# A change to a kernel

A Trainium2 kernel in raw Bass. Each change is traced through the code before it is run; then its result is given, and at the end why.

## The inputs

From the reference program:

~~~python
kernel_name = 'mk_perceiver_d1_seqx_r8_f3d151'
~~~

The reference program's inputs, by name, type and shape:

~~~text
x: float32 [32, 32, 256]
ctx_512: float32 [32, 257, 64]
L0_xattn_Wq: float32 [2048, 256]
L0_xattn_w_kc_q: float32 [16, 128, 192]
L0_xattn_w_kc_kv: float32 [16, 128, 64]
L0_xattn_W_qr: float32 [16, 192, 64]
L0_xattn_W_kr: float32 [16, 64, 64]
L0_xattn_Wo: float32 [256, 2048]
L0_attn_wq_codes: float32 [256, 2048]
L0_attn_wq_scales: float32 [8, 2048]
L0_attn_bq: float32 [2048]
L0_attn_wk_codes: float32 [256, 2048]
L0_attn_wk_scales: float32 [8, 2048]
L0_attn_bk: float32 [2048]
L0_attn_wv_codes: float32 [256, 2048]
L0_attn_wv_scales: float32 [8, 2048]
L0_attn_bv: float32 [2048]
L0_attn_wo_codes: float32 [2048, 256]
L0_attn_wo_scales: float32 [64, 256]
L0_attn_bo: float32 [256]
L0_ffn_router_weight: float32 [64, 256]
L0_ffn_gate_up_proj: float32 [64, 256, 192]
L0_ffn_down_proj: float32 [64, 96, 256]
~~~

## The kernel

This version passes the check below. Parts that the changes do not touch are left out, as marked.

~~~python
import concourse.bass as bass
from concourse import mybir
from contextlib import ExitStack
B, S, D = 32, 32, 256
NL, DC, DQ, R = 257, 64, 192, 64
H, HD = 16, 128
F = H * HD
E, I, TOPK, CAP = 64, 96, 8, 128
P = 128
T = B * S // P
BT = P // S
DCH = D // P
HP = H // 2
ROWS = BT * H * S // P
RB = ROWS // BT
QC = DQ // 2
GH = 4
GROUPS = H // GH
NOSLOT = E * CAP
ROW = D + E + 1
YROWS = (T + 1) * P
NY = 4
FC = 2
XS = ["kt1", "kt2", "cT0", "kt3", "cT1", "cT2", "hT", "qa", "qb", "cT3", "kt0", "out"]
XSPLIT = ["kt1", "kt2", "kt3", "qa", "qb", "kt0"]
XNEXT = ("hT", "qa", "qb", "kt0")
X_AT = {2: ["kt1"], 6: ["kt2"], 7: ["cT0"], 10: ["kt3"], 11: ["cT1"], 15: ["cT2", "hT"], 16: ["qa"], 18: ["qb"],
        19: ["cT3", "kt0"], 20: ["out"]}
SS = ["wo", "hT", "q0", "q1", "q2", "q3", "k0", "rT", "k1", "k2", "log", "k3", "sc", "v0", "pos", "v1", "v2", "v3",
      "pv0", "pv1", "pv2", "pv3"]
BEFORE = ("wo", "rT", "log", "pos")
BEHIND = {0: ["wo0"], 1: ["wo1"], 2: ["wo2"], 3: ["hT", "wo3"], 4: ["q0"], 5: ["q1"], 6: ["q2", "q3"], 7: ["k0", "rT"],
          8: ["k1", "k2", "log"], 9: ["k3"], 10: ["sc"], 11: ["v0", "pos"], 12: ["v1"], 13: ["v2"], 14: ["v3"],
          15: ["pv0"], 16: ["pv1"], 17: ["pv2"], 18: ["pv3"]}
WS = 16.0
STEPS = ROWS + 5
PARTS = 16
FOLD_PARTS = (0, 0, 2, 3)
PART0 = [sum(FOLD_PARTS[:g]) for g in range(GROUPS + 1)]
TILE_PARTS = dict(zip((0, 2, 3, 5, 6, 8, 9, 11, 12, 14, 15), range(PART0[GROUPS], PARTS)))
NPB = 6
BUFFER = [u % 3 for u in range(PART0[GROUPS])]
BUFFER += [(PART0[GROUPS] % 3 + n) % NPB for n in range(PARTS - PART0[GROUPS])]
NEWTON = 3
NLINKS = 6 + 2 * NEWTON
XLINKS = 2 * BT
SLINKS = NLINKS + 4
RLINKS = NLINKS + 12
NB = 8
FREE = 1
def build(nc, x, ctx_in, Wq, kcq, kckv, Wqr, Wkr, Wo_x, codes, scales, bq, bk, bv, bo, rw, gup, dnp,
          rope_cos, rope_sin, out):
    f32, bf16, f16, u32 = mybir.dt.float32, mybir.dt.bfloat16, mybir.dt.float16, mybir.dt.uint32
    ALU, ACT, AX = mybir.AluOpType, mybir.ActivationFunctionType, mybir.AxisListType
    ctx = ExitStack()
    with ctx:
        def sb(name, shape, dt=f32):
            return ctx.enter_context(nc.sbuf_tensor(name, shape, dt))
        def sem(name):
            return ctx.enter_context(nc.semaphore(name))
        bank = [ctx.enter_context(nc.psum_tensor(f"bank{n}", [P, 512], f32)) for n in range(8)]
        XE = nc.dram_tensor("expert_rows", [E * CAP, ROW], f32, kind="Internal").ap()
        Y = [nc.dram_tensor(f"expert_sums{n}", [YROWS, D], f32, kind="Internal").ap() for n in range(NY)]
        ident = sb("ident", [P, P])
        before = sb("before", [P, P], bf16)
# ... lines 66 to 70 left out
        X = sb("X", [P, T, D])
        M = sb("M", [P, DCH, H * DC])
        N = sb("N", [P, HP, D])
# ... lines 74 to 83 left out
        C = sb("C", [P, BT, 3, DC])
        Ct = sb("Ct", [P, BT, 3, DC])
        Cr = sb("Cr", [P, BT, 3, 2, DC])
        KTh = sb("KTh", [P, 2, NL + 1], f16)
        KTl = sb("KTl", [P, 2, NL + 1], f16)
        h1 = sb("h1", [P, D])
        h1T = sb("h1T", [P, DCH, P])
        qspace = sb("qspace", [P, BT * HP * S])
        q2 = [qspace[:, n * (BT * HP * S // 2):(n + 1) * (BT * HP * S // 2)].bitcast(f16).rearrange("p (b c s) -> p b c s", b=BT, c=HP)
              for n in range(2)]
        pr = sb("pr", [P, 2 * RB, NL])
        pT = sb("pT", [P, 2, 2, P])
        nmax = sb("nmax", [P, 2 * RB])
        rsum = sb("rsum", [P, 2 * RB])
        rinv = sb("rinv", [P, 2 * RB])
        On = sb("On", [P, 2, RB, DC])
        cT = sb("cT", [P, HP, P])
        st1 = sb("st1", [P, 6])
        mv1 = sb("mv1", [P, 2])
        st0 = sb("st0", [P, T, 6])
        mv0 = sb("mv0", [P, T, 2])
# ... lines 105 to 107 left out
        SPACE = 4 * 2048 + 2 * 256 + 2 * 512 + 2 * 512
        space = sb("space", [P, SPACE])
        at = [0]
        def cut(n, parts=P):
            a = at[0]
            at[0] += n
            assert at[0] <= SPACE
            return space[0:parts, a:a + n]
# ... lines 116 to 131 left out
        V = cut(F)
# ... lines 133 to 182 left out
        ew_in = [sem(f"expert_weights_in{n}") for n in range(NB)]
        xe_in = [sem(f"expert_rows_in{n}") for n in range(NB)]
        ye_out = [sem(f"expert_out{n}") for n in range(4)]
        sums_in = [sem(f"sums_in{n}") for n in range(T // FC)]
        scat, h3_free, stored = sem("scattered"), sem("h3_free"), sem("stored")
        consts, iotas, zeroed, pool_link, rw_t, rwT_ready, ob_mm, ob_ready, w_done = (sem(n) for n in (
            "consts", "iotas", "zeroed", "pool_link", "router_transposed", "rwT_ready", "obias_summed",
            "obias_ready", "w_done"))
        w_mul, w_high, bv_split = sem("w_dequantised"), sem("w_high"), sem("bv_split")
        f_a, f_b, f_ta, f_td, f_g, f_gd, f_n, f_na, f_q, f_qd, f_m, f_md = (sem(n) for n in (
            "f_rope_transposed", "f_transposed", "f_act_copied", "f_dve_copied", "f_G", "f_G_copied", "f_N", "f_N_copied",
            "f_Q", "f_Q_copied", "f_M", "f_M_copied"))
        xf = [sem("x_filled0"), sem("x_filled1")]
        xd = [sem("x_drained0"), sem("x_drained1")]
        x_high = sem("x_high")
        x_link, r_link, n_link, sT_ready, h1_ready, rope_link, roped, scored, maxed, expd, transposed, pt_ready, summed, last_ready, on_ready = (
            sem(n) for n in ("x_link", "r_link", "n_link", "sT_ready", "h1_ready", "rope_link", "roped", "scored", "maxed", "expd", "transposed",
                             "pt_ready", "summed", "last_ready", "on_ready"))
        sf = [sem("s_filled0"), sem("s_filled1")]
        sd = [sem("s_drained0"), sem("s_drained1")]
        s_high, s_link, h2_ready, shifted, s_expd, diag_ready, h3_ready, top_ready, e_ready, mask_ready, slot_ready = (
            sem(n) for n in ("s_high", "s_link", "h2_ready", "shifted", "s_expd", "diag_ready", "h3_ready", "top_ready",
                             "e_ready", "mask_ready", "slot_ready"))
        e_t, e_tc, e_gu, e_silu, e_h, e_dn, e_ye = (sem(n) for n in (
            "e_transposed", "e_xT_ready", "e_gate_up", "e_silu", "e_hidden", "e_down", "e_out_ready"))
        y_link, y_ready = sem("y_link"), sem("y_ready")
        passed = sem("passed")
        def alone(e):
            e.sem_inc(passed, 1)
        block = ctx.enter_context(nc.Block())
        XBANK = (bank[4], bank[5])
        SBANK = (bank[6], bank[7])
        def xpos(name, i, more=1):
            n, i = XS.index(name), i if name in XNEXT else i + 1
            return n % 2, i * (len(XS) // 2) + n // 2 + more
        def spos(name, j, more=1):
            name = name[:2] if name[:2] == "wo" else name
            n = SS.index(name)
            if name in BEFORE:
                j = j + 1
            return n % 2, j * (len(SS) // 2) + n // 2 + more
        def high_count(name, i):
            return (i if name in XNEXT else i + 1) * len(XSPLIT) + XSPLIT.index(name) + 1
        def wait_pos(e, sems, pos):
            e.wait_ge(sems[pos[0]], pos[1] + (FREE if sems in (xd, sd) else 0))
        def part_of(w, u):
            return w[:, u // 2, 1024 * (u % 2):1024 * (u % 2) + 1024]
        def q_halves(name, parity, half, src):
            a = 4 * (name == "qb")
            dst = q2[parity][DC * half:DC * half + DC, :, a:a + 4, :].rearrange("p b c s -> p c b s")
            return dst, src[DC * parity:DC * parity + DC, :].rearrange("p (c b s) -> p c b s", c=4, b=BT)
        @block.sync
        def _(e):
            def load_fold_first(g):
                half = g % 2
# ... lines 238 to 257 left out
            def load_part(u):
                n = BUFFER[u]
                if n in BUFFER[:u]:
                    e.wait_ge(w_done, max(v for v in range(u) if BUFFER[v] == n) + 1)
                elif n >= 3:
                    e.wait_ge(f_m, GROUPS)
                w, c, o = u // 4, u % 4 // 2, 1024 * (u % 2)
                to, here = parts[n], w_in[n]
                if w < 3:
                    e.dma_start(to[:, 0], codes[w][c * P:(c + 1) * P, o:o + 1024]).then_inc(here, 16)
                    for q in range(4):
                        e.dma_start(to[32 * q:32 * q + 32, 1],
                                    scales[w][4 * c + q:4 * c + q + 1, o:o + 1024].to_broadcast([32, 1024])).then_inc(here, 16)
                else:
                    hs = slice(4 * (u % 4), 4 * (u % 4) + 4)
                    e.dma_start(to[:, 0].rearrange("p (h d) -> p h d", h=4),
                                codes[w].rearrange("(h p) d -> p h d", p=P)[:, hs]).then_inc(here, 16)
                    for q in range(4):
                        e.dma_start(to[32 * q:32 * q + 32, 1].rearrange("p (h d) -> p h d", h=4),
                                    scales[w].rearrange("(h q) d -> q h d", q=4)[q:q + 1, hs].to_broadcast([32, 4, D])
                                    ).then_inc(here, 16)
            def load_context(i):
                bs = bass.ds(i * BT, BT)
                for c in range(2):
                    e.dma_start(C[:, :, c, :], ctx_in[bs, c * P:(c + 1) * P, :].rearrange("b p d -> p b d")).then_inc(ctx_ld, 16)
                e.dma_start(C[:, :, 2, :], ctx_in[bs, 2 * P, :].unsqueeze(0).to_broadcast([P, BT, DC])).then_inc(ctx_ld, 16)
            load_fold_first(0)
            load_fold_rest(0)
# ... lines 286 to 289 left out
            e.dma_start(X[:, :, :], x.rearrange("(t p) d -> p t d", p=P)).then_inc(x_in, 16)
            load_part(0)
            load_fold_rest(2)
            load_fold_first(3)
            load_part(1)
            load_fold_rest(3)
            load_part(2)
            for u in range(3, 6):
                load_part(u)
            e.wait_ge(roped, 2 * BT)
            load_context(1)
            for u in range(6, PARTS):
                load_part(u)
            e.wait_ge(w_done, PARTS)
            def load_expert(ex, n):
                e.dma_start(gu[:, n], gup[bass.ds(ex, 1)].rearrange("o (c p) f -> p (o c) f", p=P)).then_inc(ew_in[n], 16)
                e.dma_start(dn[:, n], dnp[bass.ds(ex, 1)].rearrange("o i d -> i (o d)")).then_inc(ew_in[n], 16)
            def load_rows(ex, n):
                e.dma_start(xe[:, n], XE[bass.ds(ex * CAP, CAP), :]).then_inc(xe_in[n], 16)
            def blank(n):
                if n < E // 8:
                    e.dma_start(XE.rearrange("(e c) d -> c e d", c=CAP)[:, 8 * n:8 * n + 8],
                                h3[:, :].unsqueeze(1).to_broadcast([P, 8, ROW])).then_inc(zero_out, 16)
                else:
                    e.dma_start(Y[n - E // 8].rearrange("(a p) d -> p a d", p=P),
                                h3[:, 0:D].unsqueeze(1).to_broadcast([P, YROWS // P, D])).then_inc(zero_out, 16)
            for n in range(NB):
                load_expert(n, n)
            for i in range(2, T):
                e.wait_ge(roped, i * (2 * BT))
                load_context(i)
                if i == 2:
                    e.wait_ge(iotas, 2)
                    for n in range(E // 8 + NY):
                        blank(n)
            e.wait_ge(h3_free, T + FREE)
            for n in range(NB):
                load_rows(n, n)
            for j in range(1, E // NB):
# ... lines 329 to 344 left out
        def _(e):
            links = [0]
            def link(ins):
                links[0] += 1
                ins.then_inc(pool_link, 1)
                e.wait_ge(pool_link, links[0])
            link(e.memset(ident[:, :], 0.0))
            e.affine_select(out=ident[:, :], in_=ident[:, :], compare_op=ALU.not_equal, fill=1.0, base=0,
                            pattern=[[-1, P]], channel_multiplier=1).then_inc(consts, 1)
            link(e.memset(ones16[:, :], 1.0))
            e.affine_select(out=before[:, :], in_=ones16[:, :], compare_op=ALU.is_gt, fill=0.0, base=0,
                            pattern=[[1, P]], channel_multiplier=-1).then_inc(consts, 1)
            link(e.iota(iota_i[:, :], pattern=[[1, E]], base=0, channel_multiplier=0))
            link(e.tensor_copy(iota_e[:, :], iota_i[:, :]))
            e.tensor_scalar(slot0[:, :], iota_e[:, :], float(CAP), float(-NOSLOT), ALU.mult, ALU.add).then_inc(iotas, 1)
            link(e.iota(spare_i[:, :], pattern=[[0, 1]], base=B * S, channel_multiplier=1))
            link(e.memset(h3[:, 0:D + E], 0.0))
            e.tensor_copy(h3[:, D + E:ROW], spare_i[:, :]).then_inc(iotas, 1)
            e.wait_ge(tab_in, 16 * 2)
            def rope_products(i):
                if not isinstance(i, int) or i > 0:
                    e.wait_ge(roped, i * (2 * BT))
                e.wait_ge(ctx_ld, i * 48 + 48)
                half = DC // 2
                e.tensor_tensor(Ct[:, :, :, 0:half], C[:, :, :, half:DC],
                                sinT[:, :, 0:half].unsqueeze(1).to_broadcast([P, BT, 3, half]), ALU.mult).then_inc(rope_link, 1)
                e.tensor_tensor(Ct[:, :, :, half:DC], C[:, :, :, 0:half],
                                sinT[:, :, half:DC].unsqueeze(1).to_broadcast([P, BT, 3, half]), ALU.mult).then_inc(rope_link, 1)
                e.wait_ge(rope_link, i * 3 + 2)
                e.tensor_tensor(C[:, :, :, :], C[:, :, :, :],
                                cosT[:, :, :].unsqueeze(1).to_broadcast([P, BT, 3, DC]), ALU.mult).then_inc(rope_link, 1)
            def rope_sums(i, b):
                e.wait_ge(rope_link, i * 3 + 3)
                if not isinstance(i, int) or i > 0:
                    e.wait_ge(summed, i * ROWS + (RB * (b + 1) - ROWS))
                    e.wait_ge(last_ready, i * BT + (b + 1 - BT))
                for d in range(2):
                    e.tensor_tensor(Cr[:, b, :, d, :], C[:, b], Ct[:, b], ALU.add).then_inc(roped, 1)
            def last_rows(i, b):
                e.wait_ge(expd, i * ROWS + RB * (b + 1))
                e.wait_ge(roped, i * (2 * BT) + 2 * b + 2)
                wait_pos(e, xf, xpos(f"cT{(b - 2) % BT}", i if b >= 2 else i - 1))
                e.tensor_tensor(On[:, b % 2], Cr[:, b, 2, 0, :].unsqueeze(1).to_broadcast([P, RB, DC]),
                                pr[:, RB * (b % 2):RB * (b % 2) + RB, NL - 1:NL].to_broadcast([P, RB, DC]),
                                ALU.mult).then_inc(last_ready, 1)
            def scatter(j):
                e.wait_ge(slot_ready, j + 1)
                alone(e)
                for k in range(TOPK):
                    e.indirect_dma_start(XE[:, :], bass.IndirectOffsetOnAxis(ap=slot[:, k:k + 1], axis=0), h3[:, :], None,
                                         bounds_check=E * CAP - 1, oob_is_err=False).then_inc(scat, 16)
            def scattered(j):
                e.wait_ge(scat, j * (16 * TOPK) + 16 * TOPK)
                e.sem_inc(h3_free, 1)
# ... lines 399 to 401 left out
            def part_low(u):
                e.wait_ge(w_high, u + 1)
                e.tensor_tensor(part_of(Wl, u), parts[BUFFER[u]][:, 0], part_of(Wh, u), ALU.subtract).then_inc(w_done, 1)
            for u in range(PART0[GROUPS]):
                part_low(u)
            def tile(i, m, last=False):
                if not last:
                    rope_products(i + 1)
# ... lines 410 to 432 left out
            def add_out(j, first):
                for n in range(NB):
# ... lines 435 to 438 left out
                    e.indirect_dma_start(Y[n % NY][:, :], bass.IndirectOffsetOnAxis(ap=etok[:, n % 4:n % 4 + 1], axis=0), ye[:, n % 4], None,
                                         bounds_check=YROWS - 1, oob_is_err=False, compute_op=ALU.add).then_inc(ye_out[n % 4], 16)
            add_out(0, True)
            for j in range(1, E // NB):
                add_out(j, False)
        @block.scalar
        def _(e):
# ... lines 446 to 448 left out
            def part_high(u):
                e.wait_ge(w_mul, u + 1)
                e.copy(part_of(Wh, u), parts[BUFFER[u]][:, 0]).then_inc(w_high, 1)
            for g in range(GROUPS):
                e.wait_ge(f_b, g + 1)
                for p in range(2):
                    e.copy(fkqT[:, 2 * p:2 * p + 2], bank[p][0:QC, :].rearrange("p (h c d) -> p h c d", h=2, c=2)).then_inc(f_ta, 1)
                for p in range(2):
                    e.copy(fWoT[:, 2 * p:2 * p + 2], bank[5 + p][:, :].rearrange("p (h d) -> p h d", h=2)).then_inc(f_ta, 1)
                e.wait_ge(f_n, g + 1)
                e.copy(N[:, 2 * g:2 * g + 2, :], bank[5][:, :].rearrange("p (c d) -> p c d", c=2)).then_inc(f_na, 1)
                for u in range(PART0[g], PART0[g + 1]):
                    part_high(u)
# ... lines 462 to 467 left out
            def x_use(name, i):
                bk_, need = xpos(name, i)
                src = XBANK[bk_]
                e.wait_ge(xf[bk_], need)
                if name == "hT":
                    dst, s = h1T[:, :, :], src[:, 0:D].rearrange("p (c t) -> p c t", c=DCH)
                elif name in ("qa", "qb"):
                    for n in range(2):
                        dst, s = q_halves(name, n, n, src)
                        ins = e.copy(dst, s)
                    ins.then_inc(x_high, 1)
                    return
                elif name[:2] == "kt":
                    e.copy(KTh[:, int(name[2]) % 2, 0:NL], src[:, 0:NL]).then_inc(x_high, 1)
                    return
                else:
                    b = int(name[2])
                    dst, s = cT[:, :, S * b:S * b + S], src[:, 0:D].rearrange("p (c t) -> p c t", c=HP)
                e.copy(dst, s).then_inc(xd[bk_], 1)
            def exp_row(i, r):
                e.wait_ge(maxed, i * ROWS + r + 1)
                if r % RB == 0:
                    b = r // RB
                    if b >= 2:
                        e.wait_ge(on_ready, i * BT + b - 1)
                    elif not isinstance(i, int) or i > 0:
                        e.wait_ge(on_ready, i * BT + (b - 1))
                s = r % (2 * RB)
                e.activation(pr[:, s, :], bank[r % 2][:, 0:NL], ACT.Exp, bias=nmax[:, s:s + 1],
                             accum_out=rsum[:, s:s + 1]).then_inc(expd, 1)
            def copy_row(i, r):
                e.wait_ge(transposed, i * ROWS + r + 1)
                if r >= 2:
                    e.wait_ge(summed, i * ROWS + r - 1)
                e.copy(pT[:, r % 2], bank[2][:, 0:2 * P].rearrange("p (c t) -> p c t", c=2)).then_inc(pt_ready, 1)
            def s_use(name, j):
                bk_, need = spos(name, j)
                src = SBANK[bk_]
                if name == "rT":
                    e.wait_ge(sf[bk_], need)
                    e.copy(h3T, src[:, 0:D].rearrange("p (c t) -> p c t", c=DCH)).then_inc(sd[bk_], 1)
                elif name == "hT":
                    e.wait_ge(sf[bk_], need)
                    e.copy(h2h, src[:, 0:D].rearrange("p (c t) -> p c t", c=DCH)).then_inc(s_high, 1)
                elif name[0] == "v":
                    e.wait_ge(sf[bk_], need)
                    e.mul(V[:, 512 * int(name[1]):512 * int(name[1]) + 512], src[:, :], 1.0 / WS).then_inc(sd[bk_], 1)
                elif name[:2] == "pv":
                    e.wait_ge(sf[bk_], need)
                    g = int(name[2])
                    e.copy(oTh[:, 4 * g:4 * g + 4, :], src[:, :].rearrange("p (h t) -> p h t", h=4)).then_inc(s_high, 1)
                elif name == "sc":
                    e.wait_ge(shifted, j + 1)
                    e.activation(sS, sS, ACT.Exp, scale=float(HD) ** -0.5).then_inc(s_expd, 1)
                elif name == "log":
                    e.wait_ge(top_ready, j + 1)
                    e.activation(etop[:, :], top[:, :], ACT.Exp, bias=ntop[:, :], accum_out=esum[:, :]).then_inc(e_ready, 1)
                    e.activation(h3[:, D:D + E], lg[:, :], ACT.Exp, bias=ntop[:, :]).then_inc(e_ready, 1)
            def spread(j, q):
                e.wait_ge(sT_ready, j + 1)
                qs = slice(32 * q, 32 * q + 32)
                e.copy(diag[qs, :, qs], sT[qs]).then_inc(diag_ready, 1)
            def tile(i, j, m, last=False):
                def uses(names):
                    for name in names:
                        t = m if name in BEFORE else j
                        if t is not None:
                            s_use(name, t)
                for r in range(STEPS):
                    if i is not None:
                        if 2 <= r <= ROWS + 1:
                            copy_row(i, r - 2)
                        if r < ROWS:
                            exp_row(i, r)
                        for name in X_AT.get(r, ()):
                            if name in XNEXT and not last:
                                x_use(name, i + 1)
                            elif name not in XNEXT and name != "out":
                                x_use(name, i)
                        if isinstance(i, int) and i == 0 and r in TILE_PARTS:
                            part_high(TILE_PARTS[r])
                    if j is not None and r in (13, 14):
                        for q in (0, 1) if r == 13 else (2, 3):
                            spread(j, q)
                    uses(BEHIND.get(r, ()))
            e.sem_inc(x_high, XSPLIT.index("qa"))
            for name in XNEXT:
                x_use(name, 0)
# ... lines 556 to 563 left out
            def expert_copy(ex, n):
                e.wait_ge(e_t, ex + 1)
                e.copy(xeT[:, n % 2], bank[n % 2][:, 0:D].rearrange("p (c t) -> p c t", c=DCH)).then_inc(e_tc, 1)
            def experts(j, last):
                for n in range(NB):
# ... lines 569 to 577 left out
        def _(e):
# ... lines 579 to 582 left out
            LINKS = {"x": (x_link, XLINKS), "s": (s_link, SLINKS), "r": (r_link, RLINKS), "n": (n_link, 0)}
            def link(ins, which, base):
                done[which] = done.get(which, 0) + 1
                s, n = LINKS[which]
                ins.then_inc(s, 1)
                e.wait_ge(s, base * n + done[which])
            def root_guess(var, y, t, which, base):
                link(e.tensor_scalar(var, var, 1e-5, None, ALU.add), which, base)
                link(e.tensor_scalar(t.bitcast(u32), var.bitcast(u32), 1, None, ALU.logical_shift_right), which, base)
                link(e.tensor_scalar(y.bitcast(u32), t.bitcast(u32), -1.0, float(0x5f3759df), ALU.mult, ALU.add), which, base)
# ... lines 593 to 620 left out
            def part_mul(u):
                e.wait_ge(w_in[BUFFER[u]], 80 * BUFFER[:u + 1].count(BUFFER[u]))
                e.scalar_tensor_tensor(parts[BUFFER[u]][:, 0], parts[BUFFER[u]][:, 0], WS, parts[BUFFER[u]][:, 1], ALU.mult, ALU.mult).then_inc(w_mul, 1)
            def rope_copies(g):
                e.wait_ge(f_a, g + 1)
                for p in range(2):
                    e.tensor_copy(fqrT[:, 2 * p:2 * p + 2], bank[2 + p][0:R, 0:4 * QC].rearrange("p (h c d) -> p h c d", h=2, c=2)).then_inc(f_td, 1)
                e.tensor_copy(fkrT, bank[4][0:R, 0:GH * DC].rearrange("p (h d) -> p h d", h=GH)).then_inc(f_td, 1)
# ... lines 629 to 653 left out
            def norm_root(which, base, mv, rs):
                root_guess(mv[:, 1:2], rs[:, 0:1], rs[:, 1:2], which, base)
                root_steps(mv[:, 1:2], rs[:, 0:1], rs[:, 1:2], which, base, (0,))
            def norm_apply(dst, t, which, base, mv, rs, ready):
                src = X[:, bass.ds(t, 1), :].rearrange("p o d -> p (o d)")
                root_steps(mv[:, 1:2], rs[:, 0:1], rs[:, 1:2], which, base, range(1, NEWTON))
                e.tensor_scalar(dst[:, 0:D], src, mv[:, 0:1], rs[:, 0:1], ALU.subtract, ALU.mult).then_inc(ready, 1)
            def x_low(name, i):
                bk_, need = xpos(name, i)
                src = XBANK[bk_]
                e.wait_ge(x_high, high_count(name, i))
                if name[:2] == "kt":
                    b = int(name[2]) % 2
                    ins = e.tensor_tensor(KTl[:, b, 0:NL], src[:, 0:NL], KTh[:, b, 0:NL], ALU.subtract)
                else:
                    for n in range(2):
                        high, s = q_halves(name, n, n, src)
                        ins = e.tensor_tensor(q_halves(name, n, 1 - n, src)[0], s, high, ALU.subtract)
                ins.then_inc(xd[bk_], 1)
            def max_row(i, r):
                e.wait_ge(scored, i * ROWS + r + 1)
                s = r % (2 * RB)
                e.tensor_reduce(nmax[:, s:s + 1], bank[r % 2][:, 0:NL], AX.X, ALU.max, negate=True).then_inc(maxed, 1)
            def normalise(i, b):
                e.wait_ge(summed, i * ROWS + RB * (b + 1))
                e.wait_ge(last_ready, i * BT + b + 1)
                link(e.tensor_tensor(On[:, b % 2], bank[3][:, 0:RB * DC].rearrange("p (r d) -> p r d", r=RB),
                                     On[:, b % 2], ALU.add), "x", i)
                s = RB * (b % 2)
                link(e.reciprocal(rinv[:, s:s + RB], rsum[:, s:s + RB]), "x", i)
                e.tensor_tensor(On[:, b % 2], On[:, b % 2], rinv[:, s:s + RB].unsqueeze(2).to_broadcast([P, RB, DC]),
                                ALU.mult).then_inc(on_ready, 1)
            def x_out(i):
                bk_, need = xpos("out", i)
                e.wait_ge(xf[bk_], need)
                src = X[:, bass.ds(i, 1), :].rearrange("p o d -> p (o d)")
                e.tensor_tensor(src, src, XBANK[bk_][:, 0:D], ALU.add).then_inc(xd[bk_], 1)
                e.wait_ge(xd[bk_], need + FREE)
                norm_stats(i, "s", i, st1, mv1)
            def softmax_sum(j):
                e.wait_ge(s_expd, j + 1)
                link(e.tensor_reduce(ssum[:, :], sS, AX.X, ALU.add), "s", j)
                link(e.reciprocal(sinv[:, :], ssum[:, :]), "s", j)
            def softmax_end(j):
                link(e.tensor_tensor(sS, sS, sinv[:, :].unsqueeze(2).to_broadcast([P, H, S]), ALU.mult), "s", j)
                e.transpose(sT, sS).then_inc(sT_ready, 1)
            def s_use(name, j):
                bk_, need = spos(name, j)
                src = SBANK[bk_]
                if name[0] in "qk":
                    e.wait_ge(sf[bk_], need)
                    g, w = int(name[1]), int(name[0] == "k")
                    e.scalar_tensor_tensor((qS, kS)[w][:, 4 * g:4 * g + 4, :], src[:, :].rearrange("p (h t) -> p h t", h=4), 1.0 / WS,
                                           bqk[:, w, 4 * g:4 * g + 4].unsqueeze(2).to_broadcast([P, 4, P]), ALU.mult, ALU.add).then_inc(sd[bk_], 1)
                elif name == "sc":
                    e.wait_ge(sf[bk_], need)
                    s3 = src[:, :].rearrange("p (h t) -> p h t", h=H)
                    link(e.tensor_reduce(smax[:, :], s3, AX.X, ALU.max), "s", j)
                    e.tensor_tensor(sS, s3, smax[:, :].unsqueeze(2).to_broadcast([P, H, S]), ALU.subtract).then_inc(sd[bk_], 1)
                    e.wait_ge(sd[bk_], need + FREE)
                    e.nop().then_inc(shifted, 1)
                elif name == "hT":
                    e.wait_ge(s_high, j * 5 + 1)
                    e.tensor_tensor(h2l, src[:, 0:D].rearrange("p (c t) -> p c t", c=DCH), h2h, ALU.subtract).then_inc(sd[bk_], 1)
                elif name[:2] == "pv":
                    g = int(name[2])
                    e.wait_ge(s_high, j * 5 + g + 2)
                    e.tensor_tensor(oTl[:, 4 * g:4 * g + 4, :], src[:, :].rearrange("p (h t) -> p h t", h=4),
                                    oTh[:, 4 * g:4 * g + 4, :], ALU.subtract).then_inc(sd[bk_], 1)
                elif name == "log":
                    e.wait_ge(sf[bk_], need)
                    e.tensor_copy(lg[:, :], src[:, 0:E]).then_inc(sd[bk_], 1)
                    e.wait_ge(sd[bk_], need + FREE)
                    alone(e)
                    link(e.max(top[:, :], lg[:, :]), "r", j)
                    e.tensor_scalar(ntop[:, :], top[:, 0:1], -1.0, None, ALU.mult).then_inc(top_ready, 1)
                    link(e.max_index(topi[:, :], top[:, :], lg[:, :]), "r", j)
                elif name == "pos":
                    e.wait_ge(sf[bk_], need)
                    link(e.tensor_tensor(sv[:, :], src[:, 0:E], slot0[:, :], ALU.add), "r", j)
                    e.scalar_tensor_tensor(sv2[:, :], src[:, 0:E], float(CAP), sv[:, :], ALU.is_lt, ALU.mult).then_inc(sd[bk_], 1)
                    e.wait_ge(sd[bk_], need + FREE)
                    link(e.tensor_tensor(count[:, :], count[:, :], mask[:, :], ALU.add), "r", j)
            def chosen(j):
# ... lines 738 to 740 left out
                with nc.allow_low_precision(reason="zeros and ones"):
                    e.tensor_reduce(mask[:, :], oh.rearrange("p k e -> p e k"), AX.X, ALU.add).then_inc(mask_ready, 1)
                e.wait_ge(mask_ready, j + 1)
            def weigh(j):
                e.wait_ge(e_ready, j * 2 + 2)
                link(e.reciprocal(einv[:, :], esum[:, :]), "r", j)
                link(e.tensor_scalar(h3[:, D:D + E], h3[:, D:D + E], einv[:, :], None, ALU.mult), "r", j)
                link(e.tensor_scalar(h3[:, D + E:ROW], h3[:, D + E:ROW], float(P), None, ALU.add), "r", j)
            def place(j):
                link(e.tensor_tensor(oh2, oh, sv2[:, :].unsqueeze(1).to_broadcast([P, TOPK, E]), ALU.mult), "r", j)
                link(e.tensor_reduce(slotf[:, :], oh2, AX.X, ALU.add), "r", j)
                e.tensor_scalar(slot[:, :], slotf[:, :], float(NOSLOT), None, ALU.add).then_inc(slot_ready, 1)
            def self_out(j):
                bk_, need = spos("wo", j)
                src = SBANK[bk_]
                e.wait_ge(sf[bk_], need)
                src2 = X[:, bass.ds(j, 1), :].rearrange("p o d -> p (o d)")
                e.scalar_tensor_tensor(src2, src[:, 0:D], 1.0 / WS, src2, ALU.mult, ALU.add).then_inc(sd[bk_], 1)
                e.wait_ge(sd[bk_], need + FREE)
                link(e.tensor_tensor(src2, src2, obias[:, :], ALU.add), "r", j)
                norm_stats(j, "r", j, st2, mv2)
            def self_out_norm(j):
                e.wait_ge(h3_free, j + FREE)
                norm_apply(h3, j, "r", j, mv2, rs2, h3_ready)
            def next_h1(i):
                e.tensor_scalar(h1[:, :], X[:, bass.ds(i, 1), :].rearrange("p o d -> p (o d)"),
                                mv0[:, bass.ds(i, 1), 0:1].rearrange("p o d -> p (o d)"), rs0[:, 0, bass.ds(i, 1)],
                                ALU.subtract, ALU.mult).then_inc(h1_ready, 1)
            def tile(i, j, m, last=False):
                done.clear()
                def uses(names):
                    for name in names:
                        t = m if name in BEFORE else j
                        if t is not None and name[:2] != "wo":
                            s_use(name, t)
                for r in range(STEPS):
                    if i is not None:
                        if r < ROWS:
                            max_row(i, r)
                        if r % RB == 2 and r > RB:
                            normalise(i, r // RB - 1)
                        for name in X_AT.get(r, ()):
                            if name in XSPLIT and name not in XNEXT:
                                x_low(name, i)
                            elif name in XSPLIT and not last:
                                x_low(name, i + 1)
                        if r == 8 and not last:
                            next_h1(i + 1)
                        if isinstance(i, int) and i == 0 and r in TILE_PARTS:
                            part_mul(TILE_PARTS[r])
                    if j is not None and r == 0:
                        x_out(j)
                        norm_root("s", j, mv1, rs1)
# ... lines 794 to 819 left out
            e.wait_ge(bv_split, 1)
            e.tensor_tensor(bvl[:, :], bvT[:, :], bvh[:, :], ALU.subtract).then_inc(bv_split, 1)
            next_h1(0)
            for name in ("qa", "qb", "kt0"):
                x_low(name, 0)
            tile(0, None, None)
            e.wait_ge(ob_mm, 1)
            e.scalar_tensor_tensor(obias[:, :], bank[7][:, 0:D], 1.0 / WS, obias[:, :], ALU.mult, ALU.add).then_inc(ob_ready, 1)
            e.wait_ge(ob_ready, 1)
            tile(1, 0, None)
            e.wait_ge(zero_out, 16 * (E // 8 + NY))
            e.tensor_scalar(h3[:, D + E:ROW], h3[:, D + E:ROW], float(-(B * S + P)), None, ALU.add).then_inc(zeroed, 1)
            e.wait_ge(zeroed, 3)
            for j in range(1, T - 2):
# ... lines 834 to 847 left out
            def weighted(m, ex):
                e.tensor_copy(etok[:, m % 4:m % 4 + 1], xe[:, m, D + E:ROW])
                e.tensor_scalar(ye[:, m % 4], bank[4 + m % 2][:, 0:D], xe[:, m, bass.ds(ex + D, 1)], None, ALU.mult).then_inc(e_ye, 1)
# ... lines 851 to 865 left out
        def _(e):
# ... lines 867 to 932 left out
            def x_use(name, i):
                bk_, need = xpos(name, i)
                dst = XBANK[bk_]
                e.wait_ge(xd[bk_], need - 1 + FREE)
                if name == "hT":
                    e.wait_ge(h1_ready, i + 1)
                    for c in range(DCH):
                        ins = e.transpose(dst[:, c * P:(c + 1) * P], h1[:, c * P:(c + 1) * P], ident[:, :])
                elif name in ("qa", "qb"):
                    wait_pos(e, xd, xpos("hT", i))
                    for n in range(4):
                        c = n + 4 * (name == "qb")
                        for k in range(DCH):
                            ins = e.matmul(dst[:, n * P:(n + 1) * P], M[:, k, c * P:(c + 1) * P], h1T[:, k, :], start=k == 0, stop=k == DCH - 1)
                elif name[:2] == "kt":
                    b = int(name[2])
                    e.wait_ge(roped, i * (2 * BT) + 2 * b + 2)
                    for c in range(2):
                        e.transpose(dst[:, c * P:(c + 1) * P], Cr[:, b, c].rearrange("p t d -> p (t d)"), ident[:, :])
                    ins = e.transpose(dst[:, 2 * P:NL], Cr[0:1, b, 2].rearrange("p t d -> p (t d)"), ident[0:1, 0:1])
                elif name[:2] == "cT":
                    b = int(name[2])
                    e.wait_ge(on_ready, i * BT + b + 1)
                    for g in range(2):
                        ins = e.transpose(dst[:, g * P:(g + 1) * P], On[:, b % 2, 2 * g:2 * g + 2, :].rearrange("p r d -> p (r d)"), ident[:, :])
                else:
                    wait_pos(e, xd, xpos("cT3", i))
                    for c in range(HP):
                        ins = e.matmul(dst[:, 0:D], cT[:, c, :], N[:, c, :], start=c == 0, stop=c == HP - 1)
                ins.then_inc(xf[bk_], 1)
            def score_row(i, r):
                b, g, q = r // RB, r % RB // 2, DC * (r % 2)
                if r % RB == 0:
                    wait_pos(e, xd, xpos(f"kt{b}", i))
                if r == 0:
                    wait_pos(e, xd, xpos("qb", i))
                e.wait_ge(expd, i * ROWS + r - 1 if r else i * ROWS)
                Q = q2[r % 2][:, b, 4 * g:4 * g + 4, :].rearrange("p c s -> p (c s)")
                e.matmul(bank[r % 2][:, 0:NL], Q, KTh[:, b % 2, 0:NL], start=True, stop=False)
                e.matmul(bank[r % 2][:, 0:NL], Q[q:q + DC], KTl[q:q + DC, b % 2, 0:NL], start=False, stop=True).then_inc(scored, 1)
            def transpose_row(i, r):
                e.wait_ge(expd, i * ROWS + r + 1)
                e.wait_ge(pt_ready, i * ROWS + r)
                for c in range(2):
                    ins = e.transpose(bank[2][:, c * P:(c + 1) * P], pr[:, r % (2 * RB), c * P:(c + 1) * P], ident[:, :])
                ins.then_inc(transposed, 1)
            def sum_row(i, r):
                b = r // RB
                e.wait_ge(pt_ready, i * ROWS + r + 1)
                if r % RB == 0:
                    e.wait_ge(on_ready, i * BT + b)
                o = DC * (r % RB)
                for c in range(2):
                    ins = e.matmul(bank[3][:, o:o + DC], pT[:, r % 2, c, :], Cr[:, b, c, 0, :], start=c == 0, stop=c == 1)
                ins.then_inc(summed, 1)
            def s_use(name, j):
                bk_, need = spos(name, j)
                dst = SBANK[bk_]
                if name not in ("wo1", "wo2", "wo3"):
                    e.wait_ge(sd[bk_], need - 1 + FREE)
                if name in ("hT", "rT"):
                    e.wait_ge(h2_ready if name == "hT" else h3_ready, j + 1)
                    src = h2 if name == "hT" else h3
                    for c in range(DCH):
                        ins = e.transpose(dst[:, c * P:(c + 1) * P], src[:, c * P:(c + 1) * P], ident[:, :])
                elif name[0] in "qk":
                    wait_pos(e, sd, spos("hT", j))
                    w = 2 * (name[0] == "k")
                    for n in range(4):
                        h = 4 * int(name[1]) + n
                        ins = split(dst[:, n * P:(n + 1) * P], [(Wh[:, w + k, h * HD:(h + 1) * HD], Wl[:, w + k, h * HD:(h + 1) * HD],
                                                                 h2h[:, k, :], h2l[:, k, :]) for k in range(DCH)])
                elif name == "sc":
                    wait_pos(e, sd, spos("k3", j))
                    for h in range(H):
                        for q in range(4):
                            qs = slice(32 * q, 32 * q + 32)
                            ins = e.matmul(dst[qs, h * S:(h + 1) * S], qS[:, h, qs], kS[:, h, qs], start=True, stop=True, tile_position=(0, 32 * q))
                elif name[0] == "v":
                    o = 512 * int(name[1])
                    ins = split(dst[:, :], [(h2h[:, k, :], h2l[:, k, :], Wh[:, 4 + k, o:o + 512], Wl[:, 4 + k, o:o + 512])
                                            for k in range(DCH)])
                elif name[:2] == "pv":
                    e.wait_ge(diag_ready, j * 4 + 4)
                    wait_pos(e, sd, spos("v3", j))
                    for n in range(4):
                        h = 4 * int(name[2]) + n
                        ins = e.matmul(dst[:, n * P:(n + 1) * P], V[:, h * HD:(h + 1) * HD], diag[:, h, :], start=True, stop=True)
                elif name[:2] == "wo":
                    if name == "wo0":
                        wait_pos(e, sd, spos("pv3", j))
                    a = 4 * int(name[2])
                    ins = split(dst[:, 0:D], [(oTh[:, h, :], oTl[:, h, :], Wh[:, 6 + h // 8, (h % 8) * D:(h % 8 + 1) * D],
                                               Wl[:, 6 + h // 8, (h % 8) * D:(h % 8 + 1) * D]) for h in range(a, a + 4)],
                                first=a == 0, last=a == 12)
                elif name == "log":
                    wait_pos(e, sd, spos("rT", j))
                    for k in range(DCH):
                        ins = e.matmul(dst[:, 0:E], h3T[:, k, :], rwT[:, k, :], start=k == 0, stop=k == DCH - 1)
                elif name == "pos":
                    e.wait_ge(mask_ready, j + 1)
                    e.matmul(dst[:, 0:E], before[:, :], mask[:, :], start=True, stop=False)
                    ins = e.matmul(dst[:, 0:E], ones16[:, :], count[:, :], start=False, stop=True)
                if name not in ("wo0", "wo1", "wo2"):
                    ins.then_inc(sf[bk_], 1)
            def skip(name, j):
                bk_, need = spos(name, j)
                e.wait_ge(sd[bk_], need - 1 + FREE)
                e.sem_inc(sf[bk_], 1)
                e.sem_inc(sd[bk_], 1)
            def x_skip(name, i):
                bk_, need = xpos(name, i)
                e.wait_ge(xd[bk_], need - 1 + FREE)
                e.sem_inc(xf[bk_], 1)
                e.sem_inc(xd[bk_], 1)
            def tile(i, j, m, last=False):
                def uses(names):
                    for name in names:
                        t = m if name[:2] == "wo" or name in BEFORE else j
                        if t is not None:
                            s_use(name, t)
                        elif name not in ("wo0", "wo1", "wo2") and (j is not None or m is not None):
                            skip(name, m + 1 if j is None else j - 1)
                for r in range(STEPS):
                    if i is not None:
                        if r < ROWS:
                            score_row(i, r)
                        if 2 <= r <= ROWS + 1:
                            transpose_row(i, r - 2)
                        if 3 <= r <= ROWS + 2:
                            sum_row(i, r - 3)
                        for name in X_AT.get(r, ()):
                            if name not in XNEXT:
                                x_use(name, i)
                            elif not last:
                                x_use(name, i + 1)
                            else:
                                x_skip(name, i + 1)
                    uses(BEHIND.get(r, ()))
            for name in XS:
# ... lines 1073 to 1120 left out
_NAMES = ["x", "ctx_512", "L0_xattn_Wq", "L0_xattn_w_kc_q", "L0_xattn_w_kc_kv", "L0_xattn_W_qr", "L0_xattn_W_kr",
# ... lines 1122 to 1132 left out
def kernel(**inputs):
# ... lines 1134 to 1138 left out
    def give(name, a):
        arrays[name + "_dram"] = a
        aps[name] = nc.dram_tensor(name + "_dram", a.shape, mybir.dt.from_np(a.dtype), kind="ExternalInput").ap()
# ... lines 1142 to 1147 left out
    out = nc.dram_tensor("out_dram", [B * S, D], mybir.dt.float32, kind="ExternalOutput").ap()
# ... lines 1149 to 1153 left out
~~~

## The check

Each version is built for the chip and then run in the instruction-level simulator with its race detector on. The run must end, and the outputs must be finite and agree with the reference within bounds. A version can fail by a data race, a semaphore race, a deadlock, NaN or inf, wrong values, a read of memory that it has not written, or a refusal by the build. The simulator fills memory that was never written with NaN and refuses most reads of bytes that still belong to an earlier tile.

## Change 1, to the kernel above

~~~diff
--- before.py
+++ after.py
@@ -24,16 +24,17 @@
 XS = ["kt1", "kt2", "cT0", "kt3", "cT1", "cT2", "hT", "qa", "qb", "cT3", "kt0", "out"]
 XSPLIT = ["kt1", "kt2", "kt3", "qa", "qb", "kt0"]
 XNEXT = ("hT", "qa", "qb", "kt0")
-X_AT = {2: ["kt1"], 6: ["kt2"], 7: ["cT0"], 10: ["kt3"], 11: ["cT1"], 15: ["cT2", "hT"], 16: ["qa"], 18: ["qb"],
-        19: ["cT3", "kt0"], 20: ["out"]}
+X_AT = {2: ["kt1"], 6: ["kt2"], 8: ["cT0"], 10: ["kt3"], 12: ["cT1"], 16: ["cT2", "hT"], 17: ["qa"], 18: ["qb"],
+        20: ["cT3", "kt0"], 21: ["out"]}
 SS = ["wo", "hT", "q0", "q1", "q2", "q3", "k0", "rT", "k1", "k2", "log", "k3", "sc", "v0", "pos", "v1", "v2", "v3",
       "pv0", "pv1", "pv2", "pv3"]
 BEFORE = ("wo", "rT", "log", "pos")
 BEHIND = {0: ["wo0"], 1: ["wo1"], 2: ["wo2"], 3: ["hT", "wo3"], 4: ["q0"], 5: ["q1"], 6: ["q2", "q3"], 7: ["k0", "rT"],
           8: ["k1", "k2", "log"], 9: ["k3"], 10: ["sc"], 11: ["v0", "pos"], 12: ["v1"], 13: ["v2"], 14: ["v3"],
-          15: ["pv0"], 16: ["pv1"], 17: ["pv2"], 18: ["pv3"]}
+          16: ["pv0"], 17: ["pv1"], 19: ["pv2"], 20: ["pv3"]}
 WS = 16.0
-STEPS = ROWS + 5
+STEPS = ROWS + 6
+NPT = 4
 PARTS = 16
 FOLD_PARTS = (0, 0, 2, 3)
 PART0 = [sum(FOLD_PARTS[:g]) for g in range(GROUPS + 1)]
@@ -92,7 +93,9 @@
         q2 = [qspace[:, n * (BT * HP * S // 2):(n + 1) * (BT * HP * S // 2)].bitcast(f16).rearrange("p (b c s) -> p b c s", b=BT, c=HP)
               for n in range(2)]
         pr = sb("pr", [P, 2 * RB, NL])
-        pT = sb("pT", [P, 2, 2, P])
+        pTh = sb("pTh", [P, NPT, 2, P], f16)
+        pTl = sb("pTl", [P, NPT, 2, P], f16)
+        Crs = sb("Crs", [P, BT, 2, 2, DC], f16)
         nmax = sb("nmax", [P, 2 * RB])
         rsum = sb("rsum", [P, 2 * RB])
         rinv = sb("rinv", [P, 2 * RB])
@@ -195,6 +198,7 @@
         xf = [sem("x_filled0"), sem("x_filled1")]
         xd = [sem("x_drained0"), sem("x_drained1")]
         x_high = sem("x_high")
+        c_split, pt_high = sem("c_split"), sem("pt_high")
         x_link, r_link, n_link, sT_ready, h1_ready, rope_link, roped, scored, maxed, expd, transposed, pt_ready, summed, last_ready, on_ready = (
             sem(n) for n in ("x_link", "r_link", "n_link", "sT_ready", "h1_ready", "rope_link", "roped", "scored", "maxed", "expd", "transposed",
                              "pt_ready", "summed", "last_ready", "on_ready"))
@@ -225,6 +229,8 @@
             return (i if name in XNEXT else i + 1) * len(XSPLIT) + XSPLIT.index(name) + 1
         def wait_pos(e, sems, pos):
             e.wait_ge(sems[pos[0]], pos[1] + (FREE if sems in (xd, sd) else 0))
+        def pt_bank(r):
+            return bank[2][:, 256 * (r % 2):256 * (r % 2) + 256].rearrange("p (c t) -> p c t", c=2)
         def part_of(w, u):
             return w[:, u // 2, 1024 * (u % 2):1024 * (u % 2) + 1024]
         def q_halves(name, parity, half, src):
@@ -296,7 +302,7 @@
             load_part(2)
             for u in range(3, 6):
                 load_part(u)
-            e.wait_ge(roped, 2 * BT)
+            e.wait_ge(roped, 3 * BT)
             load_context(1)
             for u in range(6, PARTS):
                 load_part(u)
@@ -316,7 +322,7 @@
             for n in range(NB):
                 load_expert(n, n)
             for i in range(2, T):
-                e.wait_ge(roped, i * (2 * BT))
+                e.wait_ge(roped, i * (3 * BT))
                 load_context(i)
                 if i == 2:
                     e.wait_ge(iotas, 2)
@@ -363,7 +369,7 @@
             e.wait_ge(tab_in, 16 * 2)
             def rope_products(i):
                 if not isinstance(i, int) or i > 0:
-                    e.wait_ge(roped, i * (2 * BT))
+                    e.wait_ge(roped, i * (3 * BT))
                 e.wait_ge(ctx_ld, i * 48 + 48)
                 half = DC // 2
                 e.tensor_tensor(Ct[:, :, :, 0:half], C[:, :, :, half:DC],
@@ -378,11 +384,14 @@
                 if not isinstance(i, int) or i > 0:
                     e.wait_ge(summed, i * ROWS + (RB * (b + 1) - ROWS))
                     e.wait_ge(last_ready, i * BT + (b + 1 - BT))
+                e.tensor_tensor(Crs[:, b, :, 0], C[:, b, 0:2], Ct[:, b, 0:2], ALU.add).then_inc(roped, 1)
                 for d in range(2):
                     e.tensor_tensor(Cr[:, b, :, d, :], C[:, b], Ct[:, b], ALU.add).then_inc(roped, 1)
+                e.wait_ge(roped, i * (3 * BT) + 3 * b + 2)
+                e.tensor_tensor(Crs[:, b, :, 1], Cr[:, b, 0:2, 0, :], Crs[:, b, :, 0], ALU.subtract).then_inc(c_split, 1)
             def last_rows(i, b):
                 e.wait_ge(expd, i * ROWS + RB * (b + 1))
-                e.wait_ge(roped, i * (2 * BT) + 2 * b + 2)
+                e.wait_ge(roped, i * (3 * BT) + 3 * b + 3)
                 wait_pos(e, xf, xpos(f"cT{(b - 2) % BT}", i if b >= 2 else i - 1))
                 e.tensor_tensor(On[:, b % 2], Cr[:, b, 2, 0, :].unsqueeze(1).to_broadcast([P, RB, DC]),
                                 pr[:, RB * (b % 2):RB * (b % 2) + RB, NL - 1:NL].to_broadcast([P, RB, DC]),
@@ -497,9 +506,9 @@
                              accum_out=rsum[:, s:s + 1]).then_inc(expd, 1)
             def copy_row(i, r):
                 e.wait_ge(transposed, i * ROWS + r + 1)
-                if r >= 2:
-                    e.wait_ge(summed, i * ROWS + r - 1)
-                e.copy(pT[:, r % 2], bank[2][:, 0:2 * P].rearrange("p (c t) -> p c t", c=2)).then_inc(pt_ready, 1)
+                if r >= NPT:
+                    e.wait_ge(summed, i * ROWS + r - NPT + 1)
+                e.copy(pTh[:, r % NPT], pt_bank(r)).then_inc(pt_high, 1)
             def s_use(name, j):
                 bk_, need = spos(name, j)
                 src = SBANK[bk_]
@@ -674,6 +683,11 @@
                 e.wait_ge(scored, i * ROWS + r + 1)
                 s = r % (2 * RB)
                 e.tensor_reduce(nmax[:, s:s + 1], bank[r % 2][:, 0:NL], AX.X, ALU.max, negate=True).then_inc(maxed, 1)
+            def pt_low(i, r):
+                e.wait_ge(pt_high, i * ROWS + r + 1)
+                if r >= NPT:
+                    e.wait_ge(summed, i * ROWS + r - NPT + 1)
+                e.tensor_tensor(pTl[:, r % NPT], pt_bank(r), pTh[:, r % NPT], ALU.subtract).then_inc(pt_ready, 1)
             def normalise(i, b):
                 e.wait_ge(summed, i * ROWS + RB * (b + 1))
                 e.wait_ge(last_ready, i * BT + b + 1)
@@ -777,7 +791,9 @@
                     if i is not None:
                         if r < ROWS:
                             max_row(i, r)
-                        if r % RB == 2 and r > RB:
+                        if 2 <= r <= ROWS + 1:
+                            pt_low(i, r - 2)
+                        if r % RB == 3 and r > RB:
                             normalise(i, r // RB - 1)
                         for name in X_AT.get(r, ()):
                             if name in XSPLIT and name not in XNEXT:
@@ -946,7 +962,7 @@
                             ins = e.matmul(dst[:, n * P:(n + 1) * P], M[:, k, c * P:(c + 1) * P], h1T[:, k, :], start=k == 0, stop=k == DCH - 1)
                 elif name[:2] == "kt":
                     b = int(name[2])
-                    e.wait_ge(roped, i * (2 * BT) + 2 * b + 2)
+                    e.wait_ge(roped, i * (3 * BT) + 3 * b + 3)
                     for c in range(2):
                         e.transpose(dst[:, c * P:(c + 1) * P], Cr[:, b, c].rearrange("p t d -> p (t d)"), ident[:, :])
                     ins = e.transpose(dst[:, 2 * P:NL], Cr[0:1, b, 2].rearrange("p t d -> p (t d)"), ident[0:1, 0:1])
@@ -972,18 +988,22 @@
                 e.matmul(bank[r % 2][:, 0:NL], Q[q:q + DC], KTl[q:q + DC, b % 2, 0:NL], start=False, stop=True).then_inc(scored, 1)
             def transpose_row(i, r):
                 e.wait_ge(expd, i * ROWS + r + 1)
-                e.wait_ge(pt_ready, i * ROWS + r)
+                if i or r >= 2:
+                    e.wait_ge(pt_ready, i * ROWS + r - 1)
                 for c in range(2):
-                    ins = e.transpose(bank[2][:, c * P:(c + 1) * P], pr[:, r % (2 * RB), c * P:(c + 1) * P], ident[:, :])
+                    ins = e.transpose(pt_bank(r)[:, c], pr[:, r % (2 * RB), c * P:(c + 1) * P], ident[:, :])
                 ins.then_inc(transposed, 1)
             def sum_row(i, r):
                 b = r // RB
                 e.wait_ge(pt_ready, i * ROWS + r + 1)
                 if r % RB == 0:
                     e.wait_ge(on_ready, i * BT + b)
+                    e.wait_ge(c_split, i * BT + b + 1)
                 o = DC * (r % RB)
                 for c in range(2):
-                    ins = e.matmul(bank[3][:, o:o + DC], pT[:, r % 2, c, :], Cr[:, b, c, 0, :], start=c == 0, stop=c == 1)
+                    e.matmul(bank[3][:, o:o + DC], pTh[:, r % NPT, c, :], Crs[:, b, c, 0, :], start=c == 0, stop=False)
+                    e.matmul(bank[3][:, o:o + DC], pTh[:, r % NPT, c, :], Crs[:, b, c, 1, :], start=False, stop=False)
+                    ins = e.matmul(bank[3][:, o:o + DC], pTl[:, r % NPT, c, :], Crs[:, b, c, 0, :], start=False, stop=c == 1)
                 ins.then_inc(summed, 1)
             def s_use(name, j):
                 bk_, need = spos(name, j)
@@ -1059,8 +1079,8 @@
                             score_row(i, r)
                         if 2 <= r <= ROWS + 1:
                             transpose_row(i, r - 2)
-                        if 3 <= r <= ROWS + 2:
-                            sum_row(i, r - 3)
+                        if 4 <= r <= ROWS + 3:
+                            sum_row(i, r - 4)
                         for name in X_AT.get(r, ()):
                             if name not in XNEXT:
                                 x_use(name, i)
~~~

### Trace

1. The hunks, in order.
- `X_AT`, `BEHIND`: cT, hT, qa, kt0, out and pv uses move later; `STEPS` goes from 21 to 22; `NPT = 4`.
- `pT` is replaced by f16 `pTh`, `pTl` (4 slots each); new f16 `Crs`.
- New semaphores `c_split`, `pt_high`.
- `pt_bank(r)`: columns `256*(r%2)` to `+256` of `bank[2]`, all 128 partitions.
- Sync: `roped` waits become `3 * BT` per tile.
- GpSimd `rope_products`, `rope_sums`, `last_rows`: three `roped` increments per b; `Crs` high and low halves are written; `c_split` is incremented.
- ScalarE `copy_row`: reads `pt_bank(r)`, writes `pTh`, increments `pt_high`.
- VectorE: new `pt_low` reads `pt_bank(r)` and `pTh`, writes `pTl`, increments `pt_ready`; it is called at step r+2; `normalise` moves to `r % RB == 3`.
- TensorE: kt wait on `roped`; the `pt_ready` wait in `transpose_row` is loosened by one; `sum_row` issues three matmuls per chunk, at step r+4.

2. Constants. T = 8, BT = 4, ROWS = 4*16*32/128 = 16, RB = 4. `bank[2]` is `[P, 512]` f32, 2 KiB per partition, one PSUM bank. The two halves of `pt_bank` are therefore in the same bank, on all four quadrants.

3. `roped` counts. For b the increments come as `Crs` high (3b+1), `Cr` d=0 (3b+2), `Cr` d=1 (3b+3). The low half reads `Cr[:, b, 0:2, 0, :]` and `Crs[:, b, :, 0]`, and waits for `i*12 + 3*b + 2`: 2 for i=0, b=0; 47 for i=3, b=3; 95 for i=7, b=3. That is the second increment of the same b. The kt transposes and `last_rows` wait for `3*b + 3`, which covers both d. Sync waits for `i*12` before it reloads `C`; the low-half subtraction reads neither `C` nor `Ct`, so the reload cannot touch it. The callers of `rope_sums` in the GpSimd `tile` are left out.

4. Reuse of `Crs`. Can tile i overwrite `Crs[:, b]` while `sum_row` of tile i-1 reads it? `rope_sums` first waits for `summed >= i*16 + 4*(b+1) - 16`, which is 4 for i=1, b=0 and 112 for i=7, b=3: the last row of that b in the previous tile. First read: `e.wait_ge(c_split, i * BT + b + 1)` at `r % RB == 0` follows the low write, which itself waited for the high write. Both directions are covered.

5. Slots of `pTh`, `pTl`. For r=4, `copy_row` and `pt_low` wait for `summed >= i*16 + 1`, the sum of row 0, which read slot 0. For r=15 they wait for 12, row 11, slot 3. For r<4 of tile i≥1 there is no such wait, but `copy_row` waits for `transposed >= i*16 + r + 1`; that transpose is issued at step r+2 of tile i, after all sums of tile i-1 (last at step 19), and matmuls complete in program order on TensorE. `pt_low` comes behind through `pt_high`. `sum_row(r)` waits for `pt_ready >= i*16 + r + 1`, raised after both halves exist.

6. Same bytes of `bank[2]`. `transpose_row(r)` overwrites the half used by row r-2. It waits for `pt_ready >= i*16 + r - 1`, the increment of `pt_low(r-2)`: 1 for r=2, 14 for r=15, 15 for i=1, r=0 (row 14 of tile 0). `pt_low(r-2)` waited for `pt_high`, so the ScalarE read of that half is also done. ScalarE and VectorE on one row are ordered by `e.wait_ge(pt_high, i * ROWS + r + 1)`. By address, nothing overlaps.

7. Same bank, other half, TensorE against readers. Is `transpose_row(r)` kept apart from the readers of row r-1? Tile 0:
- step 2: TensorE transposes row 0 into columns 0–255, `transposed` = 1. ScalarE `copy_row(0, 0)` waits for `transposed >= 1` and reads those columns. VectorE `pt_low(0, 0)` waits for `pt_high >= 1` and reads them too.
- step 3: TensorE `transpose_row(0, 1)` writes columns 256–511. `if i or r >= 2` is false, so its only wait is `expd >= 2`.
ScalarE issues `copy_row(0, 0)` at step 2, `exp_row(0, 1)` at step 1. So `expd >= 2` is met by an activation ahead of the copy and says nothing about it. `score_row(0, 3)`, issued just before, waits for `expd >= 2` as well. The `kt1` use at step 2 waits for `xd` and `roped`; the `xd` count it needs belongs to uses before tile 0. No wait on TensorE depends on `copy_row(0, 0)` or `pt_low(0, 0)`. The old line `e.wait_ge(pt_ready, i * ROWS + r)` gave exactly that order, and it is gone.

8. Later trips. For r=7, the wait is `pt_ready >= 6` (row 5), while `pt_low(0, 6)` gives 7; the `sum_row` issued at step 8 is row 4 and waits for 5 only. For r=15 the wait is 14 and `pt_low(14)` gives 15. In each case the VectorE read of row r-1 can run during the TensorE write of row r. Rows 1, 7 and 15 show pairs with VectorE left open.

9. Is that a fault? The Trainium skill, "PSUM — Partial Sum Buffer", states that two different engines on one bank and quadrant at once raise the collision error even at disjoint columns, that colliding reads return wrong data, and that guarding must go by bank and quadrant, not by address. Steps 7 and 8 describe such a pair.

10. ScalarE against VectorE. `copy_row(0, 1)` waits for `transposed >= 2` only and reads columns 256–511, while `pt_low(0, 0)` reads columns 0–255 after `pt_high >= 1`. Nothing orders them, and the same page counts read against read as a collision. This pair needs the transpose of row 1, so it comes just after the pair of step 7.

11. Deadlock. VectorE at step 7 runs `max_row(7)`, `pt_low(5)` (needs `summed >= 2`, TensorE step 5), then `normalise(0)` (needs `summed >= 4`, row 3, TensorE step 7). TensorE reaches that after `transpose_row(5)` (`pt_ready >= 4`, VectorE step 5). `sum_row(4)` at step 8 and `cT0` at step 8 need `on_ready >= 1` from VectorE step 7. `exp_row(8)` needs `on_ready >= 1` too, and ScalarE's earlier work does not depend on it. `normalise(3)` falls on step 19, `cT3` on 20, `out` on 21 < 22. The order of `X_AT` still follows `XS`. No cycle in the printed lines.

12. Operands and accumulation. `pt_low` has one PSUM input and an SBUF f16 output. GpSimd touches only SBUF. The six matmuls of a row use f16 on both sides, `start` on the first and `stop` on the last, and rows in `bank[3]` run one after another, so no open group loses its bits. SBUF per partition: `pT` 2048 bytes goes; `pTh` and `pTl` add 4096, `Crs` 4*2*2*64*2 = 2048, net 4096 more. The total cannot be formed, since allocations are left out.

13. Weighing. The unordered accesses to `bank[2]` exist on every schedule, first at `transpose_row(0, 1)` against `copy_row(0, 0)` and `pt_low(0, 0)`, then ScalarE against VectorE. A refusal for space would come earlier but no printed line shows it. Semaphore counts, slots and values check out. The forecast is a PSUM bank conflict reported as a data race in tile 0.

Verdict before the run: it fails with a data race (chance of passing: 12 in 100).

### Result

The version failed with a data race.

~~~text
PsumBankConflict: PSUM bank conflict (core 0): PE WRITE(bank2) and the earlier Activation READ(bank2) both use PSUM bank 2, partitions 0-31, and nothing orders them: the earlier instruction is Activation instruction #42 and engine PE is only synchronized with Activation instructions through #41.
Prior Instruction I-1655 : ACT TensorCopy wait:S[transposed]>=1 out=[dt.float16@pTh_set:[[1024, 128], [1, 256]]] in=[dt.float32@bank2_set:[[512, 128], [1, 256]]]  update:S[pt_high]++1
Current Instruction I-5956 :  PE Matmult wait:S[expd]>=2 out=[dt.float32@bank2_set+256:[[512, 128], [1, 128]]] in=[dt.float32@ident_set:[[128, 128], [1, 128]], dt.float32@pr_set+257:[[2056, 128], [1, 128]]] start_tensor_calc=True stop_tensor_calc=True is_transpose=True tile_size=(128, 128) tile_position=(0, 0) 
~~~

## Trying a fix

Steps 7, 8 and 10 found this fault. PE's `wait:S[expd]>=2` on I-5956 is `transpose_row(0, 1)`, and I-1655 is `copy_row(0, 0)` (Activation #42; PE knows only #41). The repair restores `pt_ready >= i * ROWS + r`, which also orders the ScalarE/VectorE reads.

~~~diff
--- before.py
+++ after.py
@@ -989,6 +989,5 @@
             def transpose_row(i, r):
                 e.wait_ge(expd, i * ROWS + r + 1)
-                if i or r >= 2:
-                    e.wait_ge(pt_ready, i * ROWS + r - 1)
+                e.wait_ge(pt_ready, i * ROWS + r)
                 for c in range(2):
                     ins = e.transpose(pt_bank(r)[:, c], pr[:, r % (2 * RB), c * P:(c + 1) * P], ident[:, :])
~~~

Each transpose now follows `pt_low` of the previous row, which follows its `copy_row`. The next copy waits for that transpose, so all three engines take bank 2 in turn, across tiles too. The tighter wait could close a cycle, but `transpose_row(r)` at step r+2 needs only VectorE step r+1, ahead of `normalise` there. The remaining risk is a second fault in left-out lines, such as the GpSimd order or later bank users; it looks small. Chance of passing: 87 in 100.

The patched version passed the check.

The pass confirms that with the one restored wait every use of bank 2 that the check sees is ordered; the patched version was not run on a chip. It cures the fault. Given up is the overlap between the two halves of `pt_bank`: one row's transpose no longer runs beside the reads of the row before. The f16 split, the four slots and the later steps stay. No other printed place needs mending.

## Why change 1 failed

The rule is in the Trainium skill, "PSUM — Partial Sum Buffer": two different engines that access one bank and quadrant at the same time collide even at disjoint columns, the run ends with status 1004, and colliding reads return wrong data. A chip would be harmed whenever the two overlap (not run). Before the change, `e.wait_ge(pt_ready, i * ROWS + r)` protected the bank: the copy of the preceding row, then its one reader, raised that count.

The trace in hindsight. The forecast was right. Step 7 decided it: it named the pair that the message reports, and step 9 supplied the rule. The VectorE pairs of steps 8 and 10 hold by the code, were not reached in the failing run, and are ordered in the patched version. The space doubt of step 12 is settled: the build accepted the net 4096 bytes. Left-out lines carried parts of step 3 (callers of `rope_sums`), step 7 (the `xd` count before tile 0, which the message bears out) and step 11 (`normalise` also waits on `last_ready`, raised from the GpSimd `tile`, whose calls are not printed); the pass shows no deadlock there.

To carry over. When a change double-buffers inside one PSUM bank and loosens the writer's wait to the previous user of the same columns, check each TensorE write and each ScalarE or VectorE read or write against the other engines' uses of the other half as well. Between different engines, order is needed per bank and quadrant, not per address.
